# A change to a kernel

A Trainium2 kernel in raw Bass. Each change is traced through the code before it is run; then its result is given, and at the end why.

## The inputs

The reference program's inputs, by name, type and shape:

~~~text
x: float32 [2, 512, 32, 32]
L0_conv_bn1_g: float32 [512]
L0_conv_bn1_b: float32 [512]
L0_conv_bn2_g: float32 [512]
L0_conv_bn2_b: float32 [512]
L0_conv_qw: float32 [8, 64, 64]
L0_conv_kw: float32 [8, 64, 64]
L0_conv_vw: float32 [8, 64, 64]
L0_conv_out_w: float32 [512, 512]
L0_conv_out_b: float32 [512]
L0_conv_off_dw_w: float32 [64, 1, 6, 6]
L0_conv_off_dw_b: float32 [64]
L0_conv_off_pw_w: float32 [2, 64]
L0_conv_cpb_w1: float32 [2, 128]
L0_conv_cpb_b1: float32 [128]
L0_conv_cpb_w2: float32 [128, 128]
L0_conv_cpb_b2: float32 [128]
L0_conv_cpb_w3: float32 [128, 1]
L0_conv_cpb_b3: float32 [1]
L0_conv_mlp_w1: float32 [2048, 512]
L0_conv_mlp_b1: float32 [2048]
L0_conv_mlp_w2: float32 [512, 2048]
L0_conv_mlp_b2: float32 [512]
L1_conv_gn_w: float32 [512]
L1_conv_gn_b: float32 [512]
L1_conv_qkv_w: float32 [1536, 512]
L1_conv_qkv_b: float32 [1536]
L1_conv_proj_w: float32 [512, 512]
L1_conv_proj_b: float32 [512]
~~~

## The kernel

This version passes the check below. Parts that the changes do not touch are left out, as marked.

~~~python
import math
from contextlib import ExitStack
import numpy as np
import concourse.bass as bass
from concourse import mybir
B, C, HH, WW = 2, 512, 32, 32
T = HH * WW
P = 128
CC = C // P
G, DH = 8, 64
NCH = B * CC
HD = WD = 8
J = HD * WD
HALF = T // 2
HID = 4 * C
HC = HID // P
EPS = 1e-5
STEPS = J // 2
NG = 32
GCH = C // NG
_COLS = {}
def _col(name, width):
    at = sum(w for _, w in _COLS.values())
    _COLS[name] = (at, width)
for _n, _w in (("bn1_g", CC), ("bn1_b", CC), ("bn2_g", CC), ("bn2_b", CC), ("out_b", CC), ("mlp_b2", CC),
               ("gn_w", CC), ("gn_b", CC), ("proj_b", CC), ("mlp_b1", HC), ("q_b", CC), ("k_b", CC),
# ... lines 27 to 30 left out
SMALL = sum(w for _, w in _COLS.values())
_CONST = {}
# ... lines 33 to 35 left out
NCONST = sum(w for _, w in _CONST.values())
def deformable_then_attention(nc, x_d, small_d, const_d, onehot_d, qw_d, kw_d, vw_d, ow_d, w1_d, w2_d, qkw_d, vpw_d,
# ... lines 38 to 40 left out
    ACT = mybir.ActivationFunctionType
    ALU = mybir.AluOpType
    AX = mybir.AxisListType
    X = AX.X
    outer = ExitStack()
    with outer:
        def sb(ctx, name, shape, dt=fp32):
            return ctx.enter_context(nc.sbuf_tensor(name, shape, dt))
        def pb(ctx, name, shape):
            return ctx.enter_context(nc.psum_tensor(name, shape, fp32))
        def sem(ctx, name):
            return ctx.enter_context(nc.semaphore(name))
# ... lines 53 to 56 left out
        def sm(name, a=0, b=None):
            at, w = _COLS[name]
            return small[:, at + a:at + (w if b is None else b)]
        def co(name, a=0, b=None):
            at, w = _CONST[name]
            return const[:, at + a:at + (w if b is None else b)]
        ident = co("ident")
        ow = sb(outer, "ow", [P, CC, C])
# ... lines 65 to 67 left out
        with ExitStack() as l0:
# ... lines 69 to 72 left out
            with ExitStack() as a:
# ... lines 74 to 113 left out
                def _(sp):
                    sp.dma_start(small[:, :], small_d).then_inc(s_small, 16)
                    for cc in range(CC):
                        sp.dma_start(xs[:, cc, :, :], x_d[:, cc, :, :]).then_inc(s_x[cc], 16)
                        if cc == 0:
                            sp.dma_start(qw[:, :, :], qw_d).then_inc(s_qw, 16)
                            sp.dma_start(const[:, :], const_d).then_inc(s_w, 16)
                    sp.dma_start(kw[:, :, :], kw_d).then_inc(s_w, 16)
                    sp.dma_start(vw[:, :, :], vw_d).then_inc(s_w, 16)
                    sp.dma_start(ow[:, :, :], ow_d).then_inc(ow_in, 16)
                @block.tensor
                def _(pe):
                    pe.wait_ge(s_qw, 16)
                    pe.wait_ge(s_w, 48)
                    for i in range(NCH * 2):
                        n, h = i // 2, i % 2
                        b, cc = n % B, n // B
                        pe.wait_ge(s_xn, cc + 1)
                        if i >= 4:
                            pe.wait_ge(s_qc, i - 3)
                        nc.tensor.matmul(pq[:, i % 4, :], qw[:, cc, :], xn[:, cc, b, h * HALF:(h + 1) * HALF],
                                         start=True, stop=True).then_inc(s_q, 1)
                    for i in range(B * 8):
                        b, t = i // 8, i % 8
                        if i >= 4:
                            pe.wait_ge(s_tc, i - 3)
                        for cc in range(CC):
                            mm = nc.tensor.transpose(pt[:, i % 4, cc * P:(cc + 1) * P],
                                                     xn[:, cc, b, t * P:(t + 1) * P], ident)
                        mm.then_inc(s_t, 1)
                    pe.wait_ge(s_gelu, 1)
                    pe.wait_ge(s_qc, 2 * NCH)
                    dwf = dw[:, :, :, :].rearrange("p a b c -> p (a b c)")
                    pe.wait_ge(s_tc, B * 8)
                    for v, name in enumerate(("pw_feat", "pw_x", "pw_y")):
                        for par in range(2):
                            r = slice(par * DH, (par + 1) * DH)
                            o = pq[:, 2 * v + par, :] if v < 2 else pt[:, par, :]
                            at = _COLS[name][0]
                            nc.tensor.matmul(o, small[r, at:at + P], dwf[r, :], start=True, stop=True).then_inc(s_off, 1)
                    wtf = wt.rearrange("p t (a n j) -> p t a n j", a=2, n=NCH)
                    pe.wait_ge(s_wt, 8)
                    for n in range(NCH):
                        b, cc = n // CC, n % CC
                        for par in range(2):
                            r = slice(par * DH, (par + 1) * DH)
                            for t in range(8):
                                mm = nc.tensor.matmul(pt[r, 2, n * J:(n + 1) * J],
                                                      xnt[:, b, t, cc * P + par * DH:cc * P + (par + 1) * DH],
                                                      wtf[:, t, par, n, :], start=(t == 0), stop=(t == 7))
                    mm.then_inc(s_kv, 1)
                    pe.wait_ge(s_kvc, 2)
                    for n in range(NCH):
                        mm = nc.tensor.matmul(pt[:, 3, n * J:(n + 1) * J], kw[:, n % CC, :], kv[:, n, 0, :],
                                              start=True, stop=True)
                    mm.then_inc(s_k, 1)
                    pe.wait_ge(s_tanh, 6)
                    for n in range(NCH):
                        mm = nc.tensor.matmul(pq[:, n // 4, (n % 4) * P:(n % 4 + 1) * P],
                                              kv[:, n, :, :].rearrange("p a j -> p (a j)"), vw[:, n % CC, :],
                                              start=True, stop=True)
                    mm.then_inc(s_k, 1)
                @block.scalar
                def _(act):
                    for i in range(NCH * 2):
                        n, h = i // 2, i % 2
                        b, cc = n % B, n // B
                        act.wait_ge(s_q, i + 1)
                        nc.scalar.activation(q[:, b * CC + cc, h * HALF:(h + 1) * HALF], pq[:, i % 4, :],
                                             ACT.Copy).then_inc(s_qc, 1)
                    for i in range(B * 8):
                        act.wait_ge(s_t, i + 1)
                        nc.scalar.activation(xnt[:, i // 8, i % 8, :], pt[:, i % 4, :], ACT.Copy).then_inc(s_tc, 1)
                    dwf = dw[:, :, :, :].rearrange("p a b c -> p (a b c)")
                    act.wait_ge(s_dw, 1)
                    nc.scalar.activation(dwf, dwf, ACT.Gelu, bias=sm("dw_b")).then_inc(s_gelu, 1)
                    for v, dst in enumerate((th_f, th_x, th_y)):
                        for par in range(2):
                            act.wait_ge(s_off, 2 * v + par + 1)
                            o = pq[:, 2 * v + par, :] if v < 2 else pt[:, par, :]
                            nc.scalar.activation(dst[:, par * 512:(par + 1) * 512], o, ACT.Tanh).then_inc(s_tanh, 1)
                    act.wait_ge(s_f, 1)
                    nc.scalar.activation(s1, th_f, ACT.Abs).then_inc(s_fa, 1)
                    act.wait_ge(s_fa, 1)
                    nc.scalar.activation(s1, s1, ACT.Ln, bias=1.0).then_inc(s_fa, 1)
                    nc.scalar.activation(s2, th_f, ACT.Sign).then_inc(s_fa, 1)
                    act.wait_ge(s_f, 3)
                    act.wait_ge(s_fa, 3)
                    nc.scalar.activation(hx, th_x, ACT.Abs, bias=co("neg_ix")).then_inc(s_hy, 1)
                    for t in range(8):
                        if t == 0:
                            act.wait_ge(s_f, 4)
                            act.wait_ge(s_hy, 1)
                        if t >= 2:
                            act.wait_ge(s_hv, t)
                        nc.scalar.activation((th_x, s1)[t % 2], th_y, ACT.Abs, bias=co("neg_iy", t, t + 1)).then_inc(s_hy, 1)
                    act.wait_ge(s_kv, 1)
                    nc.scalar.activation(kv[:, :, 0, :], pt[:, 2, :].rearrange("p (n j) -> p n j", n=NCH),
                                         ACT.Copy).then_inc(s_kvc, 1)
                    act.wait_ge(s_k, 2)
                    for h in range(2):
                        nc.scalar.activation(vall[:, h * 4:(h + 1) * 4, :].rearrange("p a b -> p (a b)"), pq[:, h, :],
                                             ACT.Copy).then_inc(s_kc, 1)
                @block.vector
                def _(dve):
# ... lines 219 to 295 left out
            with ExitStack() as bctx:
# ... lines 297 to 349 left out
                LAST_M = STEPS - 1
                UN = 2 * STEPS
# ... lines 352 to 367 left out
                def _(sp):
                    sp.nop()
                @block.tensor
                def _(pe):
# ... lines 372 to 376 left out
                    def third(slot, pair_last):
                        for ih in range(2):
                            for jb in range(2):
                                at = ih * J + jb * 32
                                mm = nc.tensor.matmul(sim[at:at + 32, :], wz[:, slot, :], h2[:, slot, jb, ih, :],
                                                      start=False, stop=pair_last, skip_group_check=True)
                        mm.then_inc(l3_done, 1)
# ... lines 384 to 392 left out
                    def turn(r):
                        if not (isinstance(r, int) and r < 2):
                            pe.wait_ge(ao_done, 2 * r - 2)
                        for i in range(4):
                            mm = nc.tensor.transpose(miscf[:, i * P:(i + 1) * P], sims[:, i * P:(i + 1) * P], ident)
                        mm.then_inc(turned, 1)
# ... lines 399 to 467 left out
                def _(act):
                    def hi(u, jb):
                        nc.scalar.activation(h1h[:, u, :], p1[:, jb, :], ACT.Relu).then_inc(hi_done, 1)
# ... lines 471 to 476 left out
                    def exp(r):
                        act.wait_ge(shifted, r)
                        nc.scalar.activation(prob[:, :, :], prob[:, :, :], ACT.Exp).then_inc(exp_done, 1)
                    def copy_pt(r):
                        act.wait_ge(turned_back, r)
                        if not (isinstance(r, int) and r < 2):
                            act.wait_ge(pv_done, 2 * r - 2)
                        nc.scalar.activation(pts[:, :], miscf, ACT.Copy).then_inc(pt_copied, 1)
                    def copy_out(r, n, pp, ih):
                        act.wait_ge(pv_done, 2 * r - 1 + ih)
                        rr = slice(pp * DH, (pp + 1) * DH)
                        o = (ao[rr, n, ih * HALF:(ih + 1) * HALF] if isinstance(n, int) else
                             ao[rr, bass.ds(n, 1), ih * HALF:(ih + 1) * HALF].rearrange("p a t -> p (a t)"))
                        nc.scalar.activation(o, miscf[rr, :], ACT.Copy).then_inc(ao_done, 1)
                    def step(n, par, m, prev, nxt, parity=None):
                        sp_ = m % 2 if parity is None else parity
# ... lines 493 to 531 left out
                def _(dve):
                    def lo(u, jb):
                        nc.vector.scalar_tensor_tensor(out=h1l[:, u, :], in0=p1[:, jb, :], scalar=0.0,
                                                       in1=h1h[:, u, :].bitcast(fp32), op0=ALU.max,
                                                       op1=ALU.subtract).then_inc(lo_done, 1)
                    def window(m, slot):
                        at = _COLS["w3_window"][0] + 31
                        src = (small[:, at - m:at - m + 32] if isinstance(m, int) else
                               small[:, bass.ds(at - m, 32)])
                        nc.vector.tensor_copy(wz[:, slot, :], src).then_inc(wz_ready, 1)
                    def shift(r):
# ... lines 543 to 594 left out
                def _(pool):
                    pool.dma_start(onehot[:, :], onehot_d).then_inc(const_ready, 16)
                    nc.gpsimd.memset(vh[0:64, :, :].bitcast(fp32), 0.0).then_inc(rows_own, 1)
                    w1r = sm("w1_rows")[:, None, :].to_broadcast([P, 2, P])
                    b1r = sm("b1_rows")[:, None, :].to_broadcast([P, 2, P])
                    featf = feat[:, :, :, :].rearrange("p a n j -> p (a n j)")
                    def make_rows(n, par, m, slot):
                        s = (2 * n + par) * STEPS + m
                        own = 3 * s + 1
                        at = par * (NCH * J) + n * J + m
                        f = (featf[:, at:at + 33:32] if isinstance(at, int) else featf[:, bass.ds(at, 2, 32)])
                        if isinstance(s, int) and s == 0:
                            pool.wait_ge(rows_own, 1)
                        else:
                            pool.wait_ge(rows_ready, s)
                            pool.sem_inc(pool_held, 1)
                        nc.gpsimd.tensor_tensor(v1[:, :, :], w1r, f[:, :, None].to_broadcast([P, 2, P]), ALU.mult
                                                ).then_inc(rows_own, 1)
                        pool.wait_ge(rows_own, own + 1)
                        nc.gpsimd.tensor_tensor(v2[:, :, :], v1[:, :, :], b1r, ALU.add).then_inc(rows_own, 1)
                        pool.wait_ge(rows_own, own + 2)
                        nc.gpsimd.tensor_tensor(vh[64:P, :, :], v1[64:P, :, :],
                                                sm("b1_rows")[64:P, None, :].to_broadcast([64, 2, P]), ALU.add
                                                ).then_inc(rows_own, 1)
                        pool.wait_ge(rows_own, own + 3)
                        if not (isinstance(s, int) and s < 2):
                            pool.wait_ge(l1_done, 2 * s - 2)
                        nc.gpsimd.tensor_tensor(tsl[:, slot, :, :], v2[:, :, :], vh[:, :, :].bitcast(fp32),
                                                ALU.subtract).then_inc(rows_ready, 1)
                    def copy_queries(n, r, prev):
                        if prev:
                            pool.wait_ge(seed_done, r)
                            pool.sem_inc(pool_held, 1)
                        dyn = not isinstance(n, int)
                        qsrc = q[:, bass.ds(n, 1), :].rearrange("p a t -> p (a t)") if dyn else q[:, n, :]
                        ksrc = kall[:, bass.ds(n, 1), :].rearrange("p a t -> p (a t)") if dyn else kall[:, n, :]
                        nc.gpsimd.tensor_copy(qs[:, :], qsrc).then_inc(kq_ready, 1)
                        nc.gpsimd.tensor_copy(ks[:, :], ksrc).then_inc(kq_ready, 1)
                    def copy_values(r, pn, pp):
                        if not (isinstance(r, int) and r < 2):
                            pool.wait_ge(pv_done, 2 * r - 2)
                            pool.sem_inc(pool_held, 1)
                        vsrc = (vall[:, pn, pp * DH:(pp + 1) * DH] if isinstance(pn, int) else
                                vall[:, bass.ds(pn, 1), pp * DH:(pp + 1) * DH].rearrange("p a t -> p (a t)"))
                        nc.gpsimd.tensor_copy(vs[:, :], vsrc).then_inc(vs_ready, 1)
                    def step(n, par, m, prev, nxt, parity=None):
                        sp_ = m % 2 if parity is None else parity
                        r = 2 * n + par
                        make_rows(n, par, m, sp_)
                        if isinstance(m, int) and m == 0 and par == 0:
                            copy_queries(n, r, prev)
                        if isinstance(m, int) and m == 3 and prev:
                            copy_values(r, n if par == 1 else n - 1, 1 - par)
                    walk(pool, step)
                    copy_values(2 * NCH, NCH - 1, 1)
# ... lines 650 to 653 left out
        with ExitStack() as c:
            HPP = 2
            PARTS = HC // HPP
            NB = 2 * B
            PW = HPP * P
# ... lines 659 to 686 left out
            def _(sp):
                for e in range(PARTS):
                    if e > 0:
                        sp.wait_ge(split_lo, 2 * e)
                    sp.dma_start(raw1[:, :, :], w1_d[:, :, e * PW:(e + 1) * PW]).then_inc(raw_in, 16)
                    sp.dma_start(raw2[:, :, :], w2_d[:, e * HPP:(e + 1) * HPP, :]).then_inc(raw_in, 16)
                    if e == 1:
                        sp.wait_ge(sum_ready, D0)
                        sp.dma_start(qkw, qkw_d).then_inc(aw_in, 16)
                        sp.dma_start(vpw, vpw_d).then_inc(aw_in, 16)
                        sp.dma_start(pw[:, :, :], pw_d).then_inc(aw_in, 16)
            @block.gpsimd
            def _(pool):
                def split(e, par):
                    if not isinstance(e, int) or e >= 2:
                        pool.wait_ge(sum_ready, CC * NB * (e - 1) + D0)
                    pool.wait_ge(raw_in, 32 * e + 32)
                    pool.sem_inc(pool_held, 1)
                    nc.gpsimd.tensor_copy(up_h[:, par, :, :], raw1[:, :, :]).then_inc(split_hi, 1)
                    nc.gpsimd.tensor_copy(down_h[:, par, :, :], raw2[:, :, :]).then_inc(split_hi, 1)
                    for i, (lo, raw, hi) in enumerate(((up_l, raw1, up_h), (down_l, raw2, down_h))):
                        pool.wait_ge(split_hi, 2 * e + i + 1)
                        pool.sem_inc(pool_held, 1)
                        nc.gpsimd.tensor_tensor(lo[:, par, :, :], raw[:, :, :], hi[:, par, :, :].bitcast(fp32),
                                                ALU.subtract).then_inc(split_lo, 1)
                split(0, 0)
                split(1, 1)
                with pool.Fori(1, PARTS // 2) as r:
                    split(2 * r, 0)
                    split(2 * r + 1, 1)
            @block.tensor
            def _(pe):
                def hidden(e, par, k, s):
                    if k == 0:
                        pe.wait_ge(split_lo, 2 * e + 2)
                    for i in range(HPP):
                        pe.wait_ge(h_free, HPP * s + i + 1)
                        pe.sem_inc(pe_held, 1)
                        for n, (w, x) in enumerate(((up_h, xbh), (up_h, xbl), (up_l, xbh))):
                            for ci in range(CC):
                                mm = nc.tensor.matmul(pa[:, (HPP * k + i) % 4, :], w[:, par, ci, i * P:(i + 1) * P],
                                                      x[:, ci, k, :], start=(n == 0 and ci == 0),
                                                      stop=(n == 2 and ci == CC - 1))
                        mm.then_inc(h_ready, 1)
                def back(e, par, k, s):
                    pe.wait_ge(hdl_ready, HPP * s + HPP)
                    for oc in range(CC):
                        pe.wait_ge(summed, D0 + CC * s + oc - 3)
                        pe.sem_inc(pe_held, 1)
                        for n, (w, x) in enumerate(((down_h, hdh), (down_l, hdh), (down_h, hdl))):
                            for i in range(HPP):
                                mm = nc.tensor.matmul(pd[:, oc, :], w[:, par, i, oc * P:(oc + 1) * P],
                                                      x[:, k % 2, i, :], start=(n == 0 and i == 0),
                                                      stop=(n == 2 and i == HPP - 1))
                        mm.then_inc(sum_ready, 1)
                pe.wait_ge(ow_in, 16)
                for k in range(NB):
                    for oc in range(CC):
                        d = CC * k + oc
                        if d >= 4:
                            pe.wait_ge(summed, d - 3)
                        for ci in range(CC):
                            mm = nc.tensor.matmul(pd[:, oc, :], ow[:, ci, oc * P:(oc + 1) * P],
                                                  ao[:, k // 2 * CC + ci, (k % 2) * HALF:(k % 2 + 1) * HALF],
                                                  start=(ci == 0), stop=(ci == CC - 1))
                        mm.then_inc(sum_ready, 1)
                pe.wait_ge(xb_ready, CC)
                hidden(0, 0, 0, 0)
                pe.wait_ge(xb_ready, CC * NB)
                def two_parts(r, last):
                    for j in range(2 * NB):
                        s = 2 * NB * r + j
                        if not (last and j == 2 * NB - 1):
                            j1 = j + 1
                            hidden(2 * r + j1 // NB, j1 // NB % 2, j1 % NB, s + 1)
                        back(2 * r + j // NB, j // NB, j % NB, s)
                with pe.Fori(0, PARTS // 2 - 1) as r:
                    two_parts(r, False)
                two_parts(PARTS // 2 - 1, True)
            @block.scalar
            def _(act):
                act.sem_inc(h_free, 4)
                act.wait_ge(bn2_ready, 1)
                for k in range(NB):
                    for oc in range(CC):
                        act.wait_ge(summed, CC * k + oc + 1)
                        nc.scalar.activation(xbh[:, oc, k, :], xs[:, oc, k // 2, (k % 2) * HALF:(k % 2 + 1) * HALF],
                                             ACT.Identity, bias=sm("bn2_b", oc, oc + 1), scale=bn2_s[:, oc:oc + 1]
                                             ).then_inc(xbh_ready, 1)
                def part(e):
                    for k in range(NB):
                        s = NB * e + k
                        at = _COLS["mlp_b1"][0]
                        for i in range(HPP):
                            if not (isinstance(e, int) and s == 0):
                                act.wait_ge(hdl_ready, HPP * s + i - 1)
                            act.wait_ge(h_ready, HPP * s + i + 1)
                            act.sem_inc(act_held, 1)
                            bias = (small[:, at + HPP * e + i:at + HPP * e + i + 1] if isinstance(e, int) else
                                    small[:, bass.ds(HPP * e + (at + i), 1)])
                            nc.scalar.activation(gl[:, i, :], pa[:, (HPP * k + i) % 4, :], ACT.Gelu, bias=bias
                                                 ).then_inc(h_free, 1)
                            act.wait_ge(sum_ready, D0 + CC * s - CC)
                            act.wait_ge(h_free, 4 + HPP * s + i + 1)
                            act.sem_inc(act_held, 1)
                            nc.scalar.activation(hdh[:, k % 2, i, :], gl[:, i, :], ACT.Copy).then_inc(hdh_ready, 1)
                act.wait_ge(xb_ready, CC * NB)
                part(0)
                with act.Fori(1, PARTS) as e:
                    part(e)
            @block.vector
            def _(dve):
                def xk(oc, k):
                    return xs[:, oc, k // 2, (k % 2) * HALF:(k % 2 + 1) * HALF]
                nc.vector.tensor_scalar(bn2_s[:, :], sm("bn2_g"), 1.0 / math.sqrt(1.0 + EPS), None, ALU.mult
                                        ).then_inc(bn2_ready, 1)
                dve.wait_ge(bn2_ready, 1)
                for k in range(NB):
                    for oc in range(CC):
                        d = CC * k + oc
                        dve.wait_ge(sum_ready, d + 1)
                        nc.vector.scalar_tensor_tensor(out=xk(oc, k), in0=pd[:, oc, :], scalar=sm("out_b", oc, oc + 1),
                                                       in1=xk(oc, k), op0=ALU.add, op1=ALU.add).then_inc(summed, 1)
                        dve.wait_ge(summed, d + 1)
                        if d >= 2:
                            dve.wait_ge(xb_ready, d - 1)
                        nc.vector.tensor_scalar(xt[:, oc % 2, :], xk(oc, k), bn2_s[:, oc:oc + 1], sm("bn2_b", oc, oc + 1),
                                                ALU.mult, ALU.add).then_inc(xt_ready, 1)
                        dve.wait_ge(xt_ready, d + 1)
                        dve.wait_ge(xbh_ready, d + 1)
                        nc.vector.tensor_tensor(xbl[:, oc, k, :], xt[:, oc % 2, :], xbh[:, oc, k, :].bitcast(fp32),
                                                ALU.subtract).then_inc(xb_ready, 1)
                def hidden_rest(s, k):
                    for i in range(HPP):
                        dve.wait_ge(sum_ready, D0 + CC * s - CC)
                        dve.wait_ge(hdh_ready, HPP * s + i + 1)
                        dve.sem_inc(dve_held, 1)
                        nc.vector.tensor_tensor(hdl[:, k % 2, i, :], gl[:, i, :], hdh[:, k % 2, i, :].bitcast(fp32),
                                                ALU.subtract).then_inc(hdl_ready, 1)
                def add(s, k, last=False):
                    for oc in range(CC):
                        dve.wait_ge(sum_ready, D0 + CC * s + oc + 1)
                        dve.wait_ge(summed, D0 + CC * s + oc - (CC * NB - 1))
                        dve.sem_inc(dve_held, 1)
                        if last:
                            nc.vector.scalar_tensor_tensor(out=xk(oc, k), in0=pd[:, oc, :],
                                                           scalar=sm("mlp_b2", oc, oc + 1), in1=xk(oc, k),
                                                           op0=ALU.add, op1=ALU.add).then_inc(summed, 1)
                        else:
                            nc.vector.tensor_tensor(xk(oc, k), pd[:, oc, :], xk(oc, k), ALU.add).then_inc(summed, 1)
                    if last:
                        dve.wait_ge(summed, D0 + CC * s + CC)
                        for oc in range(CC):
                            ins = nc.vector.bn_stats(stats[:, k // 2, k % 2, oc, :], xk(oc, k))
                        ins.then_inc(stats_done, 1)
                def part(e, last):
                    for k in range(NB):
                        s = NB * e + k
                        hidden_rest(s, k)
                        if not (isinstance(e, int) and s == 0):
                            add(s - 1, (k - 1) % NB, last and k > 0)
                part(0, False)
                with dve.Fori(1, PARTS - 1) as e:
                    part(e, False)
                part(PARTS - 1, True)
                add(NB * PARTS - 1, NB - 1, True)
        with ExitStack() as d:
            att = sb(d, "att", [P, CC, T])
            xg = sb(d, "xg", [P, CC, T])
            qhl = sb(d, "qhl", [P, 2, 2, T], f32r)
            khh = sb(d, "khh", [P, 2, 2, T], f32r)
            kll = sb(d, "kll", [P, 2, 2, T], f32r)
            qlo = sb(d, "qlo", [P, T], f32r)
            va = sb(d, "va", [P, 8, C])
            pr = sb(d, "pr", [P, 4, T])
            ptr = (ao[:, CC + 2:CC + 4, :].rearrange("p a (b c) -> p a b c", c=P), sb(d, "ptr", [P, 2, 8, P]))
            mv = sb(d, "mv", [P, 2, CC * B])
            dev = sb(d, "dev", [P, CC * B])
            gsc = sb(d, "gsc", [P, CC, B])
            gbi = sb(d, "gbi", [P, CC, B])
            mvt = sb(d, "mvt", [P, CC * B, 2])
            rmax = sb(d, "rmax", [P, 4])
            rmx8 = sb(d, "rmx8", [P, 4])
            rsum = sb(d, "rsum", [P, 4])
            rinv = sb(d, "rinv", [P, 4])
            ps = pb(d, "ps", [P, 2, T])
            pp_ = pb(d, "pp_", [P, 2, HALF])
            po = pb(d, "po", [P, HALF])
            pq2 = pb(d, "pq2", [P, HALF])
            banks = [ps[:, i // 2, (i % 2) * HALF:(i % 2 + 1) * HALF] for i in range(4)]
            def made_in(c, t):
                return pq2[:, :] if c % CC or t in (0, 3) else pp_[:, t - 1, :]
            st_own = sem(d, "st_own")
            st_v = sem(d, "st_v")
            gm = sem(d, "gm")
            gd = sem(d, "gd")
            sq = sem(d, "sq")
            gready = sem(d, "gready")
            xg_ready = sem(d, "xg_ready")
            pj = sem(d, "pj")
            pj_used = sem(d, "pj_used")
            made = sem(d, "made")
            rounded = sem(d, "rounded")
            rest = sem(d, "rest")
            dup = sem(d, "dup")
            qk_done = sem(d, "qk_done")
            mx = sem(d, "mx")
            mx8 = sem(d, "mx8")
            ex = sem(d, "ex")
            ri = sem(d, "ri")
            nm = sem(d, "nm")
            tr = sem(d, "tr")
            tra = sem(d, "tra")
            trb = sem(d, "trb")
            pv = sem(d, "pv")
            pvc = sem(d, "pvc")
            fin = sem(d, "fin")
            stored = sem(d, "stored")
            block = d.enter_context(nc.Block())
            HP = CC
            TT = T // P
            UN2 = HP * TT * 2
            MAKE_AT = {2: 0, 4: 1, 6: 2, 8: 3}
            VT = 8
            @block.sync
            def _(sp):
                for b in range(B):
                    for hp in range(HP):
                        c = b * HP + hp
                        sp.wait_ge(rounded, 4 * (c + 1))
                        sp.wait_ge(rest, 4 * (c + 1))
                        for hh in range(2):
                            mine, other = slice(hh * DH, (hh + 1) * DH), slice((1 - hh) * DH, (2 - hh) * DH)
                            sp.dma_start(qhl[other, c % 2, hh, :].bitcast(fp32), qlo[mine, :].bitcast(fp32)).then_inc(dup, 16)
                            sp.dma_start(khh[other, c % 2, hh, :].bitcast(fp32), khh[mine, c % 2, hh, :].bitcast(fp32)).then_inc(dup, 16)
                            sp.dma_start(kll[other, c % 2, hh, :].bitcast(fp32), kll[mine, c % 2, hh, :].bitcast(fp32)).then_inc(dup, 16)
                    for i in range(8):
                        sp.wait_ge(fin, 8 * b + i + 1)
                        oc, th = i // 2, i % 2
                        sp.dma_start(out_d[:, oc, b, th * HALF:(th + 1) * HALF],
                                     xs[:, oc, b, th * HALF:(th + 1) * HALF]).then_inc(stored, 16)
                sp.wait_ge(stored, 16 * 8 * B)
            @block.tensor
            def _(pe):
                pe.wait_ge(gm, 1)
                nc.tensor.matmul(po[:, 0:CC * B], co("group_mean"), mv[:, 0, :], start=True, stop=True
                                 ).then_inc(gd, 1)
                pe.wait_ge(gm, 2)
                nc.tensor.matmul(pq2[:, 0:CC * B], co("group_mean"), dev[:, :], start=True, stop=True
                                 ).then_inc(gd, 1)
                pe.wait_ge(aw_in, 48)
                def project(b, i, lhs, rhs):
                    n = 2 * VT * b + i
                    if n >= 4:
                        pe.wait_ge(pj_used, n - 3)
                    for ci in range(CC):
                        mm = nc.tensor.matmul(banks[i % 4], lhs(ci), rhs(ci), start=(ci == 0), stop=(ci == CC - 1))
                    mm.then_inc(pj, 1)
                def make(c, t):
                    n = 4 * c + t
                    if c % HP == 0:
                        pe.wait_ge(*((gready, 1) if n == 0 else (rest, 4 * c if t < 3 else n - 2)))
                    else:
                        pe.wait_ge(rest, n)
                    at = (t // 2) * C + (c % HP) * P
                    for ci in range(CC):
                        mm = nc.tensor.matmul(made_in(c, t), qkw[:, ci, at:at + P], xg[:, ci, (t % 2) * HALF:(t % 2 + 1) * HALF],
                                              start=(ci == 0), stop=(ci == CC - 1))
                    mm.then_inc(made, 1)
                def scores(b, v):
                    u, c, tt, hh = b * UN2 + v, b * HP + v // 16, v // 2 % TT, v % 2
                    if v % 16 == 0:
                        pe.wait_ge(dup, 96 * (c + 1))
                    if v >= 2:
                        pe.wait_ge(ex, u - 1)
                    else:
                        pe.wait_ge(pj_used, 2 * VT * b + VT)
                    for sh in range(2):
                        cols = slice(sh * HALF, (sh + 1) * HALF)
                        nc.tensor.matmul(ps[:, hh, cols], qhl[:, c % 2, hh, tt * P:(tt + 1) * P], khh[:, c % 2, hh, cols],
                                         start=True, stop=False)
                        mm = nc.tensor.matmul(ps[:, hh, cols], qhl[:, c % 2, hh, tt * P:(tt + 1) * P],
                                              kll[:, c % 2, hh, cols], start=False, stop=True)
                    mm.then_inc(qk_done, 1)
                def turn(b, v):
                    u = b * UN2 + v
                    pe.wait_ge(nm, u + 1)
                    if u > 0:
                        pe.wait_ge(tra, u)
                        pe.wait_ge(trb, u)
                    for st in range(8):
                        mm = nc.tensor.transpose(pp_[:, st // 4, (st % 4) * P:(st % 4 + 1) * P],
                                                 pr[:, u % 4, st * P:(st + 1) * P], ident)
                        if st % 4 == 3:
                            mm.then_inc(tr, 1)
                def weighted(b, g, part):
                    hp, n = g // TT, b * (UN2 // 2) + g
                    if part == 0:
                        pe.wait_ge(tra, 2 * n + 2)
                        pe.wait_ge(trb, 2 * n + 2)
                        if n % 4 == 0 and n > 0:
                            pe.wait_ge(pvc, n // 4)
                    for st in range(4 * part, 4 * part + 4):
                        for hh in range(2):
                            at = (2 * hp + hh) * DH
                            mm = nc.tensor.matmul(po[hh * DH:(hh + 1) * DH, (n % 4) * P:(n % 4 + 1) * P],
                                                  va[:, st, at:at + DH], ptr[n % 2][:, hh, st, :],
                                                  start=(st == 0), stop=(st == 7), skip_group_check=True)
                    if part == 1:
                        mm.then_inc(pv, 1)
                for b in range(B):
                    pe.wait_ge(xg_ready, CC * (b + 1))
                    for t in range(4):
                        make(b * HP, t)
                    for i in range(VT):
                        project(b, i, lambda ci: xg[:, ci, i * P:(i + 1) * P], lambda ci: vpw[:, ci, :])
                    for v in range(UN2):
                        scores(b, v)
                        if v >= 6:
                            weighted(b, v // 2 - 3, v % 2)
                        if v >= 2:
                            turn(b, v - 2)
                        if v % 16 in MAKE_AT and v // 16 < HP - 1:
                            make(b * HP + v // 16 + 1, MAKE_AT[v % 16])
                    weighted(b, UN2 // 2 - 3, 0)
                    turn(b, UN2 - 2)
                    weighted(b, UN2 // 2 - 3, 1)
                    turn(b, UN2 - 1)
                    for g in (UN2 // 2 - 2, UN2 // 2 - 1):
                        weighted(b, g, 0)
                        weighted(b, g, 1)
                    pe.wait_ge(pvc, (UN2 // 8) * (b + 1))
                    for i in range(8):
                        oc, th = i // 2, i % 2
                        project(b, VT + i, lambda ci: pw[:, ci, oc * P:(oc + 1) * P],
                                lambda ci: att[:, ci, th * HALF:(th + 1) * HALF])
            @block.scalar
            def _(act):
                act.wait_ge(sq, 1)
                nc.scalar.activation(gsc[:, :, :], gsc[:, :, :], ACT.Sqrt).then_inc(sq, 1)
                def round_(c, t):
                    n = 4 * c + t
                    act.wait_ge(made, n + 1)
                    dst, bias = (qhl, "q_b") if t < 2 else (khh, "k_b")
                    for hh in range(2):
                        mine = slice(hh * DH, (hh + 1) * DH)
                        at = _COLS[bias][0] + c % HP
                        ins = nc.scalar.activation(dst[mine, c % 2, hh, (t % 2) * HALF:(t % 2 + 1) * HALF],
                                                   made_in(c, t)[mine, :],
                                                   ACT.Identity, bias=small[mine, at:at + 1])
                    ins.then_inc(rounded, 1)
                def half_copy(b, v):
                    u = b * UN2 + v
                    act.wait_ge(tr, 2 * u + 1)
                    if u >= 4:
                        act.wait_ge(pv, (u - 4) // 2 + 1)
                    nc.scalar.activation(ptr[u // 2 % 2][:, u % 2, 0:4, :], pp_[:, 0, :].rearrange("p (a b) -> p a b", a=4),
                                         ACT.Copy).then_inc(tra, 1)
                def out_copy(b, g):
                    n = b * (UN2 // 2) + g
                    act.wait_ge(pv, n + 1)
                    nc.scalar.activation(att[:, g // TT, (g // 4 % 2) * HALF:(g // 4 % 2 + 1) * HALF], po[:, :],
                                         ACT.Copy).then_inc(pvc, 1)
                for b in range(B):
                    act.wait_ge(gready, 1)
                    for cc in range(CC):
                        if b > 0:
                            act.wait_ge(pj_used, 2 * VT * b)
                        nc.scalar.activation(xg[:, cc, :], xs[:, cc, b, :], ACT.Identity, bias=gbi[:, cc, b:b + 1],
                                             scale=gsc[:, cc, b:b + 1]).then_inc(xg_ready, 1)
                    for t in range(4):
                        round_(b * HP, t)
                    for v in range(UN2):
                        u = b * UN2 + v
                        if v >= 2:
                            half_copy(b, v - 2)
                        act.wait_ge(mx8, u + 1)
                        if u >= 4:
                            act.wait_ge(tr, 2 * u - 6)
                        nc.scalar.activation(pr[:, u % 4, :], ps[:, u % 2, :], ACT.Exp, bias=rmx8[:, u % 4:u % 4 + 1],
                                             scale=DH ** -0.5, accum_out=rsum[:, u % 4:u % 4 + 1]).then_inc(ex, 1)
                        if v % 16 - 1 in MAKE_AT and v // 16 < HP - 1:
                            round_(b * HP + v // 16 + 1, MAKE_AT[v % 16 - 1])
                        if v >= 6 and v % 2 == 1 and (v // 2 - 3) % 4 == 3:
                            out_copy(b, v // 2 - 3)
                    half_copy(b, UN2 - 2)
                    half_copy(b, UN2 - 1)
                    out_copy(b, UN2 // 2 - 1)
            @block.vector
            def _(dve):
                own = 0
                def chain(ins):
                    nonlocal own
                    own += 1
                    ins.then_inc(st_v, 1)
                    dve.wait_ge(st_v, own)
                for i in range(CC * B):
                    last = nc.vector.bn_aggr(mvt[:, i, :], stats[:, i % B, :, i // B, :])
                chain(last)
                nc.vector.tensor_copy(mv[:, 0, :], mvt[:, :, 0]).then_inc(gm, 1)
                dve.wait_ge(gd, 1)
                chain(nc.vector.tensor_tensor(mv[:, 1, :], po[:, 0:8], mvt[:, :, 0], ALU.subtract))
                chain(nc.vector.tensor_tensor(mv[:, 1, :], mv[:, 1, :], mv[:, 1, :], ALU.mult))
                nc.vector.tensor_tensor(dev[:, :], mv[:, 1, :], mvt[:, :, 1], ALU.add).then_inc(gm, 1)
                dve.wait_ge(gd, 2)
                gs = gsc[:, :, :].rearrange("p a b -> p (a b)")
                nc.vector.tensor_scalar(gs, pq2[:, 0:8], EPS, None, ALU.add).then_inc(sq, 1)
                dve.wait_ge(sq, 2)
                chain(nc.vector.reciprocal(gs, gs))
                chain(nc.vector.tensor_tensor(gsc[:, :, :], gsc[:, :, :], sm("gn_w")[:, :, None].to_broadcast([P, CC, B]),
                                              ALU.mult))
                gb = gbi[:, :, :].rearrange("p a b -> p (a b)")
                chain(nc.vector.tensor_tensor(gb, gs, po[:, 0:8], ALU.mult))
                nc.vector.tensor_tensor(gbi[:, :, :], sm("gn_b")[:, :, None].to_broadcast([P, CC, B]), gbi[:, :, :],
                                        ALU.subtract).then_inc(gready, 1)
                def keep_rest(c, t):
                    n = 4 * c + t
                    dve.wait_ge(rounded, n + 1)
                    if t == 0 and c > 0:
                        dve.wait_ge(dup, 96 * c)
                    cols = slice((t % 2) * HALF, (t % 2 + 1) * HALF)
                    for hh in range(2):
                        mine = slice(hh * DH, (hh + 1) * DH)
                        at = _COLS["q_b" if t < 2 else "k_b"][0] + c % HP
                        hi = (qhl if t < 2 else khh)[mine, c % 2, hh, cols]
                        lo = qlo[mine, cols] if t < 2 else kll[mine, c % 2, hh, cols]
                        ins = nc.vector.scalar_tensor_tensor(out=lo, in0=made_in(c, t)[mine, :], scalar=small[mine, at:at + 1],
                                                             in1=hi.bitcast(fp32), op0=ALU.add, op1=ALU.subtract)
                    ins.then_inc(rest, 1)
                def half_copy(b, v):
                    u = b * UN2 + v
                    dve.wait_ge(tr, 2 * u + 2)
                    if u >= 4:
                        dve.wait_ge(pv, (u - 4) // 2 + 1)
                    nc.vector.tensor_copy(ptr[u // 2 % 2][:, u % 2, 4:8, :], pp_[:, 1, :].rearrange("p (a b) -> p a b", a=4)
                                          ).then_inc(trb, 1)
                def inverse(b, v):
                    u = b * UN2 + v
                    w = slice(u % 4, u % 4 + 1)
                    dve.wait_ge(ex, u + 1)
                    if u >= 4:
                        dve.wait_ge(nm, u - 3)
                    nc.vector.reciprocal(rinv[:, w], rsum[:, w]).then_inc(ri, 1)
                for b in range(B):
                    for t in range(4):
                        keep_rest(b * HP, t)
                    for i in range(VT):
                        dve.wait_ge(pj, 2 * VT * b + i + 1)
                        nc.vector.tensor_tensor(va[:, i, :], banks[i % 4], sm("v_b"), ALU.add).then_inc(pj_used, 1)
                    for v in range(UN2):
                        u = b * UN2 + v
                        w = slice(u % 4, u % 4 + 1)
                        dve.wait_ge(qk_done, u + 1)
                        nc.vector.tensor_reduce(rmax[:, w], ps[:, u % 2, :], X, ALU.max, negate=True).then_inc(mx, 1)
                        dve.wait_ge(mx, u + 1)
                        if u >= 4:
                            dve.wait_ge(ex, u - 3)
                        nc.vector.tensor_scalar(rmx8[:, w], rmax[:, w], DH ** -0.5, None, ALU.mult).then_inc(mx8, 1)
                        if v >= 1:
                            inverse(b, v - 1)
                        if v >= 2:
                            half_copy(b, v - 2)
                        if v % 16 - 1 in MAKE_AT and v // 16 < HP - 1:
                            keep_rest(b * HP + v // 16 + 1, MAKE_AT[v % 16 - 1])
                    inverse(b, UN2 - 1)
                    half_copy(b, UN2 - 2)
                    half_copy(b, UN2 - 1)
                    for i in range(8):
                        oc, th = i // 2, i % 2
                        cols = slice(th * HALF, (th + 1) * HALF)
                        dve.wait_ge(pj, 2 * VT * b + VT + i + 1)
                        dve.wait_ge(xg_ready, CC * (b + 1))
                        nc.vector.scalar_tensor_tensor(out=xs[:, oc, b, cols], in0=banks[i % 4],
                                                       scalar=sm("proj_b", oc, oc + 1), in1=xg[:, oc, cols],
                                                       op0=ALU.add, op1=ALU.add).then_inc(pj_used, 1)
                        dve.wait_ge(pj_used, 2 * VT * b + VT + i + 1)
                        dve.sem_inc(fin, 1)
            @block.gpsimd
            def _(pool):
                for u in range(B * UN2):
                    pool.wait_ge(ri, u + 1)
                    nc.gpsimd.tensor_scalar(pr[:, u % 4, :], pr[:, u % 4, :], rinv[:, u % 4:u % 4 + 1],
                                            1.0, ALU.mult, ALU.mult).then_inc(nm, 1)
def kernel(**inputs):
    import concourse.bacc as bacc
    from concourse import mybir as _mybir
    from concourse.bass_utils import run_bass_kernel_spmd
    def arr(name):
        return np.asarray(inputs[name])
    L0, L1 = "L0_conv_", "L1_conv_"
    cols = lambda v, k: v.reshape(k, P).T
    small = np.zeros((P, SMALL), np.float32)
    def put(name, v):
        at, w = _COLS[name]
        small[:, at:at + w] = v
    for name, key, k in (("bn1_g", L0 + "bn1_g", CC), ("bn1_b", L0 + "bn1_b", CC), ("bn2_g", L0 + "bn2_g", CC),
                         ("bn2_b", L0 + "bn2_b", CC), ("out_b", L0 + "out_b", CC), ("mlp_b2", L0 + "mlp_b2", CC),
                         ("gn_w", L1 + "gn_w", CC), ("gn_b", L1 + "gn_b", CC), ("proj_b", L1 + "proj_b", CC),
                         ("mlp_b1", L0 + "mlp_b1", HC)):
        put(name, cols(arr(key), k))
    qkv_b = arr(L1 + "qkv_b").reshape(G, 3, DH)
    put("q_b", cols(qkv_b[:, 0].reshape(C), CC))
    put("k_b", cols(qkv_b[:, 1].reshape(C), CC))
    put("v_b", np.broadcast_to(qkv_b[:, 2].reshape(1, C), (P, C)))
    both = lambda v: np.concatenate([v, v], axis=0)
    put("dw_w", both(arr(L0 + "off_dw_w").reshape(DH, 36)))
    put("dw_b", both(arr(L0 + "off_dw_b").reshape(DH, 1)))
    put("cpb_b2", arr(L0 + "cpb_b2").reshape(P, 1))
    put("cpb_b3", np.broadcast_to(arr(L0 + "cpb_b3").reshape(1, 1), (P, 1)))
    w3 = np.zeros((P, 63), np.float32)
    w3[:, 31] = arr(L0 + "cpb_w3")[:, 0]
    put("w3_window", w3)
    put("cpb_w2", arr(L0 + "cpb_w2"))
    w1c = arr(L0 + "cpb_w1")
    axis = (np.arange(P) // 32) % 2
    put("w1_rows", w1c[axis])
    b1_rows = np.zeros((P, P), np.float32)
    b1_rows[axis == 1] = arr(L0 + "cpb_b1")
    put("b1_rows", b1_rows)
    pwo = arr(L0 + "off_pw_w")
    put("pw_feat", both(pwo[axis].T))
    put("pw_x", both(pwo[np.zeros(P, int)].T))
    put("pw_y", both(pwo[np.ones(P, int)].T))
    const = np.zeros((P, NCONST), np.float32)
    def putc(name, v):
        at, w = _CONST[name]
        const[:, at:at + w] = v
    p = np.arange(P)
    j = np.arange(J)
    putc("ident", np.eye(P, dtype=np.float32))
    putc("grid_x", np.broadcast_to(j % WD, (P, J)))
    putc("grid_y", np.broadcast_to(j // WD, (P, J)))
    putc("grid_feat", np.where(axis[:, None] == 0, j % WD, j // WD))
    putc("query_pos", (np.float32(2.0) * (p % 32).astype(np.float32) / np.float32(WW - 1) - np.float32(1.0))[:, None])
    putc("neg_ix", -(p % 32)[:, None])
    putc("neg_iy", -(4 * np.arange(8)[None, :] + (p // 32)[:, None]))
    putc("group_mean", (p[:, None] // GCH == p[None, :] // GCH) / GCH)
    i = np.arange(T)
    onehot = np.zeros((P, T), np.float32)
    for part in range(2):
        onehot[part * 64 + i % WW, i] = 1
        onehot[part * 64 + 32 + i // WW, i] = 1
    def diagonal(w):
        o = np.zeros((P, CC, P), np.float32)
        for g in range(G):
            a = (g % 2) * DH
            o[a:a + DH, g // 2, a:a + DH] = w[g].T
        return o
    rows = lambda w, k: w.reshape(k, P, -1).transpose(1, 0, 2)
    qkv_w = arr(L1 + "qkv_w").reshape(G, 3, DH, C)
    qk_w = np.concatenate([qkv_w[:, 0].reshape(C, C).T, qkv_w[:, 1].reshape(C, C).T], axis=1)
    data = [
        ("x", arr("x").reshape(B, CC, P, T).transpose(2, 1, 0, 3)),
        ("small", small), ("const", const), ("onehot", onehot),
        ("qw", diagonal(arr(L0 + "qw"))), ("kw", diagonal(arr(L0 + "kw"))), ("vw", diagonal(arr(L0 + "vw"))),
        ("ow", rows(arr(L0 + "out_w").T, CC)), ("w1", rows(arr(L0 + "mlp_w1").T, CC)),
        ("w2", rows(arr(L0 + "mlp_w2").T, HC)), ("qkw", rows(qk_w, CC)),
        ("vpw", rows(qkv_w[:, 2].reshape(C, C).T, CC)), ("pw", rows(arr(L1 + "proj_w").T, CC)),
    ]
    nc = bacc.Bacc("TRN2", target_bir_lowering=False, num_devices=1)
    arrays, args = {}, []
    for name, a in data:
        a = np.ascontiguousarray(a)
        arrays[f"in_{name}"] = a
        args.append(nc.dram_tensor(f"in_{name}", a.shape, _mybir.dt.from_np(a.dtype), kind="ExternalInput").ap())
    out = nc.dram_tensor("out", (P, CC, B, T), _mybir.dt.float32, kind="ExternalOutput").ap()
    deformable_then_attention(nc, *args, out)
    r = run_bass_kernel_spmd(nc, [arrays], core_ids=[0])
    got = r.results[0]["out"]
    return np.ascontiguousarray(got.transpose(2, 1, 0, 3)).reshape(B, C, HH, WW)
~~~

## The check

Each version is built for the chip and then run in the instruction-level simulator with its race detector on. The run must end, and the outputs must be finite and agree with the reference within bounds. A version can fail by a data race, a semaphore race, a deadlock, NaN or inf, wrong values, a read of memory that it has not written, or a refusal by the build. The simulator fills memory that was never written with NaN and refuses most reads of bytes that still belong to an earlier tile.

## Change 1, to the kernel above

~~~diff
--- before.py
+++ after.py
@@ -984,8 +984,8 @@
                     if part == 0:
                         pe.wait_ge(tra, 2 * n + 2)
                         pe.wait_ge(trb, 2 * n + 2)
-                        if n % 4 == 0 and n > 0:
-                            pe.wait_ge(pvc, n // 4)
+                        if n % 2 == 0 and n >= 4:
+                            pe.wait_ge(pvc, n // 2 - 1)
                     for st in range(4 * part, 4 * part + 4):
                         for hh in range(2):
                             at = (2 * hp + hh) * DH
@@ -1002,20 +1002,20 @@
                         project(b, i, lambda ci: xg[:, ci, i * P:(i + 1) * P], lambda ci: vpw[:, ci, :])
                     for v in range(UN2):
                         scores(b, v)
-                        if v >= 6:
-                            weighted(b, v // 2 - 3, v % 2)
+                        if v >= 5:
+                            weighted(b, (v - 5) // 2, 1 - v % 2)
                         if v >= 2:
                             turn(b, v - 2)
                         if v % 16 in MAKE_AT and v // 16 < HP - 1:
                             make(b * HP + v // 16 + 1, MAKE_AT[v % 16])
-                    weighted(b, UN2 // 2 - 3, 0)
+                    weighted(b, UN2 // 2 - 3, 1)
                     turn(b, UN2 - 2)
-                    weighted(b, UN2 // 2 - 3, 1)
+                    weighted(b, UN2 // 2 - 2, 0)
                     turn(b, UN2 - 1)
-                    for g in (UN2 // 2 - 2, UN2 // 2 - 1):
-                        weighted(b, g, 0)
-                        weighted(b, g, 1)
-                    pe.wait_ge(pvc, (UN2 // 8) * (b + 1))
+                    weighted(b, UN2 // 2 - 2, 1)
+                    weighted(b, UN2 // 2 - 1, 0)
+                    weighted(b, UN2 // 2 - 1, 1)
+                    pe.wait_ge(pvc, (UN2 // 4) * (b + 1))
                     for i in range(8):
                         oc, th = i // 2, i % 2
                         project(b, VT + i, lambda ci: pw[:, ci, oc * P:(oc + 1) * P],
@@ -1045,8 +1045,8 @@
                 def out_copy(b, g):
                     n = b * (UN2 // 2) + g
                     act.wait_ge(pv, n + 1)
-                    nc.scalar.activation(att[:, g // TT, (g // 4 % 2) * HALF:(g // 4 % 2 + 1) * HALF], po[:, :],
-                                         ACT.Copy).then_inc(pvc, 1)
+                    to, at = (g - 1) % TT * P, (g - 1) % 4 * P
+                    nc.scalar.activation(att[:, g // TT, to:to + 2 * P], po[:, at:at + 2 * P], ACT.Copy).then_inc(pvc, 1)
                 for b in range(B):
                     act.wait_ge(gready, 1)
                     for cc in range(CC):
@@ -1065,12 +1065,13 @@
                             act.wait_ge(tr, 2 * u - 6)
                         nc.scalar.activation(pr[:, u % 4, :], ps[:, u % 2, :], ACT.Exp, bias=rmx8[:, u % 4:u % 4 + 1],
                                              scale=DH ** -0.5, accum_out=rsum[:, u % 4:u % 4 + 1]).then_inc(ex, 1)
+                        if v >= 8 and v % 4 == 0:
+                            out_copy(b, v // 2 - 3)
                         if v % 16 - 1 in MAKE_AT and v // 16 < HP - 1:
                             round_(b * HP + v // 16 + 1, MAKE_AT[v % 16 - 1])
-                        if v >= 6 and v % 2 == 1 and (v // 2 - 3) % 4 == 3:
-                            out_copy(b, v // 2 - 3)
                     half_copy(b, UN2 - 2)
                     half_copy(b, UN2 - 1)
+                    out_copy(b, UN2 // 2 - 3)
                     out_copy(b, UN2 // 2 - 1)
             @block.vector
             def _(dve):
~~~

### Trace

1. The hunks, with UN2 = 64, HP = 4, TT = 8, and 32 groups g per batch.
- Hunk 1: in `weighted`, the TensorE wait on `pvc` goes from every fourth n to every even n >= 4, with value n//2 - 1. It guards `po`.
- Hunk 2: `weighted` is issued one v earlier (part 0 at odd v, part 1 at even v). The tail is reordered and the last `pvc` wait becomes 16*(b+1).
- Hunk 3: `out_copy` reads 256 columns of `po` into 256 columns of `att`, instead of all 512.
- Hunk 4: `out_copy` runs on ScalarE at v = 8, 12, ..., 60, ahead of `round_`, with one more call in the tail.

2. Shape of `po`. `po = pb(d, "po", [P, HALF])` holds 512 fp32 per partition, 2 KiB, one bank if it starts on a bank boundary. The four PSUM tensors take 4 + 2 + 1 + 1 = 8 banks, all of PSUM, and each is a whole number of banks, so `po` is exactly one bank. Group n writes columns (n%4)*128 to +128, on partitions 0-63 for hh = 0 and 64-127 for hh = 1. Every quadrant of the bank is written by each group.

3. Coverage of `weighted`. v = 5 gives (g 0, part 0), v = 6 gives ((6-5)//2 = 0, part 1), v = 7 gives (1, 0), v = 8 gives (1, 1), v = 9 gives (2, 0), v = 63 gives (29, 0). The tail issues (29, 1), (30, 0), (30, 1), (31, 0), (31, 1). Each group gets both parts once, in order, and `pv` reaches 32 per batch. Only one group is open in the bank at a time for each hh, so `start=(st == 0)` clears no bits of an unfinished group.

4. Coverage of `out_copy`. v = 8 gives g = 1, v = 12 gives g = 3, v = 60 gives g = 27: 14 calls. The tail adds g = 29 and 31: 16 per batch, which equals `(UN2 // 4) * (b + 1)` at b = 0. For g = 1: to = 0, at = 0, `att[:, 0, 0:256]` from `po[:, 0:256]`. For g = 3: to = 256, at = 256. For g = 5: to = 512, at = 0. For g = 31: to = 768, at = 256, `att[:, 3, 768:1024]`. Groups g-1 and g wrote those `po` columns, since n%4 = g%4 (32 divides by 4), and `act.wait_ge(pv, n + 1)` orders the read after both. All of `att` is written before the projection, which waits for `pvc` 16*(b+1). ScalarE reading fp32 from PSUM and writing SBUF is legal.

5. Is a column range of `po` overwritten before its copy ends? n = 4 writes columns 0:128 and waits `pvc` >= 1, the copy of g = 1 (columns 0:256). n = 5 follows n = 4 in the TensorE stream, after that wait. n = 6 writes 256:384 and waits `pvc` >= 2, the copy of g = 3. n = 32 (b = 1, g = 0) waits 15, the copy of g = 29, and the wait for 16 has already passed. By address, each overwrite is guarded. `pvc` has a single incrementing engine, ScalarE, whose queue is strict FIFO, so the counts are unambiguous.

6. Can the streams deadlock? TensorE `weighted(g, 0)` at v = 2g+5 waits `tra`, `trb` >= 2n+2, the half copies of u = 2g+1 = v-4. `turn(v-4)` was issued at v-2. ScalarE issues `half_copy(v-4)` at the top of its iteration v-2 and VectorE at the end of its iteration v-2, which needs `scores(v-2)`, already issued.
- `half_copy(u)` waits `pv` >= (u-4)//2 + 1. For u = 4 that is `pv` 1, from TensorE v = 6 `weighted(0, 1)`, which has no waits and precedes `turn(4)` in the same iteration.
- `out_copy(1)` at ScalarE v = 8 waits `pv` >= 2, from TensorE v = 8 `weighted(1, 1)`, right after `scores(8)`. `scores(8)` needs `ex` >= 7, from ScalarE v = 6.
- n = 4 part 0 at TensorE v = 13 needs the copy from ScalarE v = 8; n = 6 at v = 17 needs the one from v = 12. Both come from earlier iterations.
- Tail: n = 30 part 0 waits `pvc` 14 (g = 27, ScalarE v = 60) and `tra` 62 (`half_copy(61)`, ScalarE v = 63). `half_copy(62)` waits `pv` 30, from (29, 1), issued before `turn(62)`. `half_copy(63)` also waits 30. The tail copies wait `pv` 30 and 32, and (31, 0) needs `tra` 64, which comes before those copies.
No cycle forms.

7. `ptr` slots. `half_copy(u)` writes `ptr[u//2 % 2]` and waits for group (u-4)//2, the previous user of that slot, to finish through `pv`. The reads by group n wait `tra`, `trb` >= 2n+2. These waits do not depend on the issue position, so the earlier issue leaves `ptr` ordered.

8. Do ScalarE and TensorE now touch the bank of `po` together? The Trainium skill, page "PSUM — Partial Sum Buffer", states that two engines on one bank and quadrant at once collide even at disjoint columns, and that PSUM must be guarded by bank and quadrant, not by address. Before the change, a copy of all four groups waited `pv` n+1 and the next group (n%4 == 0) waited for that copy, so the bank had one user at a time.
After the change, take the copy of g = 1: ScalarE v = 8, after the Exp of u = 8, reading `po[:, 0:256]` on all partitions. TensorE at v = 9 issues `weighted(0, 2, 0)`, writing columns 256:384. n = 2 fails `n >= 4`, so no `pvc` wait exists. Among its other waits:
- `scores(9)` waits `ex` >= 8, the Exp of v = 7, before the copy.
- `turn(6)` at v = 8 waits `nm` 7 and `tra` 6, from ScalarE v = 7.
- `tra` >= 6 again in `weighted`.
None implies that the copy has finished. In the other direction the copy waits only `pv` >= 2, while group 2 ends at `pv` 3. The two accesses are unordered.

9. Do later trips close it? Part 1 of group 2 at TensorE v = 10 follows `scores(10)`, waiting `ex` >= 9, the Exp of v = 8, which precedes the copy; `turn(7)` waits `tra` 7, from the top of ScalarE v = 8. It is unordered as well. The copy of g = 3 (ScalarE v = 12, columns 256:512) faces n = 4 at TensorE v = 13, which waits only `pvc` 1; the copy of g = 3 is count 2. In the tail the copy of g = 29 faces group 31, whose `tra` 64 comes just before that copy. The overlap recurs at almost every copy.

10. Moved `round_`. It now follows `out_copy` at even v, while `round_` fires at v%16 in {3, 5, 7, 9}, odd values. The two never share an iteration, so nothing changes for `pq2`.

11. Weighing. Indices, counts and address-level ordering close in steps 3 to 7, and no deadlock appears. The one fault is the TensorE write to `po[:, 256:384]` against the ScalarE read of `po[:, 0:256]`, same bank and quadrants, with no semaphore between them, first at b = 0, v = 8 to 9. The missing order is structural; the remaining doubt is whether the detector judges by bank or only by bytes. The forecast is a PSUM bank conflict reported as a data race.

Verdict before the run: it fails with a data race (chance of passing: 17 in 100).

### Result

The version failed with a data race.

~~~text
PsumBankConflict: PSUM bank conflict (core 0): Activation READ(po) and the earlier PE WRITE(po) both use PSUM bank 6, partitions 0-31, and nothing orders them: the earlier instruction is PE instruction #12461 and engine Activation is only synchronized with PE instructions through #12444.
Prior Instruction I-8469 :  PE Matmult out=[dt.float32@po_set+256:[[512, 64], [1, 128]]] in=[dt.float32@ao_set+6400:[[8192, 128], [1, 128]], dt.float32@va_set+1024:[[4096, 128], [1, 64]]] start_tensor_calc=False stop_tensor_calc=False tile_size=(128, 64) tile_position=(0, 0) 
Current Instruction I-11851 : ACT Activation wait:S[pv]>=2 out=[dt.float32@att_set:[[4096, 128], [1, 256]]] in=[dt.float32@po_set:[[512, 128], [1, 256]], 0, 1, 0] func=ActivationFunctionType.Copy  update:S[pvc]++1
Prior Instruction Traceback:
  File 
~~~

## Trying a fix

Step 8 found it. The Activation read of `po` columns 0:256, waiting `pv` >= 2, is the copy of g = 1; the PE write at `po_set+256` is group 2 (n = 2). Both use bank 6. PE #12461 lies beyond the synchronized #12444, and hunk 1's even-n wait leaves them unordered.

~~~diff
--- before.py
+++ after.py
@@ -985,6 +985,6 @@
                         pe.wait_ge(tra, 2 * n + 2)
                         pe.wait_ge(trb, 2 * n + 2)
-                        if n % 2 == 0 and n >= 4:
-                            pe.wait_ge(pvc, n // 2 - 1)
+                        if n % 2 == 0 and n > 0:
+                            pe.wait_ge(pvc, n // 2)
                     for st in range(4 * part, 4 * part + 4):
                         for hh in range(2):
@@ -1071,6 +1071,6 @@
                             round_(b * HP + v // 16 + 1, MAKE_AT[v % 16 - 1])
                     half_copy(b, UN2 - 2)
+                    out_copy(b, UN2 // 2 - 3)
                     half_copy(b, UN2 - 1)
-                    out_copy(b, UN2 // 2 - 3)
                     out_copy(b, UN2 // 2 - 1)
             @block.vector
~~~

Each even n now waits for the copy of g = n-1, from ScalarE's preceding iteration, so `po` has one user at a time. The risk is the tail: n = 30 waits `pvc` 15 before `turn(63)`, so the copy of g = 29 must precede `half_copy(63)`, which the swap supplies. At b = 1, n = 32 waits 16, already passed. Counts stay 16 per batch; another hidden conflict is the remaining doubt. Chance of passing: 92 in 100.

The patched version passed the check.

The run confirms that the two edits together pass; neither ran alone, and the patched version was not run on a chip. The patch cures the fault. It gives up the overlap of a copy with the next group's matmuls, but keeps the earlier issue and the 256-column copies. The forecast's "from ScalarE's preceding iteration" is false for g = 29 and 31, which are copied in the tail.

## Why change 1 failed

The Trainium skill, page "PSUM — Partial Sum Buffer", states that two engines on one bank and quadrant collide even at disjoint columns, with an error status and mostly wrong reads. Before the change, the copy's `pv` wait and `if n % 4 == 0 and n > 0: pe.wait_ge(pvc, n // 4)` kept all matmul groups off the bank during a copy. After it, nothing kept group 2's matmuls and the copy of g = 1 apart. A chip would be harmed whenever such a copy and a matmul overlap in time (not run).

The trace in hindsight. Step 8 decided it, and its wait counts hold: `turn(6)` waits `tra` >= 6, `weighted` with n = 2 waits 2n + 2 = 6, and both counts come from `half_copy(0, 5)` at ScalarE v = 7, before the copy. The result settles the doubt of step 11: between two engines in PSUM, the detector judges by bank and partitions, not by bytes. Step 9 holds for the tail as well. There the new wait of n = 30 stands before `turn(b, UN2 - 1)`, so the patch moves the copy of g = 29 ahead of `half_copy(b, UN2 - 1)`; without that move the two engines would wait for each other. Steps 8 and 9 rest on printed lines.

To carry over. When a PSUM evacuation is split into column ranges so that matmuls can continue, compute whether the ranges share one 2 KiB bank and quadrant. If they do, every copy must be ordered through semaphores, directly or by way of other waits, against every matmul that writes that bank and quadrant, in one direction or the other.
